# First version of a hand-synchronised pre-LN attention plus top-2 mixture-of-experts kernel: a step-pipelined attention schedule over shared PSUM banks, followed by a looped expert phase

A Trainium2 kernel in raw Bass, reviewed for correctness before it was run.

## The reference

~~~python
import numpy as np
import jax
import jax.numpy as jnp
def _softmax(x, axis=-1):
    return jax.nn.softmax(x, axis=axis)
def _gelu(x):
    return jax.nn.gelu(x, approximate=True)
def _silu(x):
    return jax.nn.silu(x)
def _sigmoid(x):
    return jax.nn.sigmoid(x)
def _layernorm(x, axis=-1, eps=1e-05):
    m = jnp.mean(x, axis=axis, keepdims=True)
    v = jnp.var(x, axis=axis, keepdims=True)
    return (x - m) / jnp.sqrt(v + eps)
def _scatter_add(tgt, idx, src, axis=0):
    return tgt.at[idx].add(src)
def _segment_sum(src, seg, n):
    return jax.ops.segment_sum(src, seg, n)
kernel_name = 'mk_seq_preln_d1_jaxref_r8_f7ae14'
def setup_inputs(seed: int=0):
    np.random.seed(seed)
    _w = jnp.asarray
    def _L0_attn_setup():
        import jax, jax.numpy as jnp
        import numpy as np
        DIM = 128
        HEADS = 16
        NEG = 10000000000.0
        def split_heads(v, heads):
            b, s, d = v.shape
            hd = d // heads
            v = v.reshape(b, s, hd, heads)
            return jnp.transpose(v, (0, 3, 1, 2))
        def merge_heads(v):
            b, h, s, hd = v.shape
            v = jnp.transpose(v, (0, 2, 3, 1))
            return v.reshape(b, s, h * hd)
        key = jax.random.key(seed)
        kx, kq, kk, kv, ko = jax.random.split(key, 5)
        x = jax.random.normal(kx, (2, 256, DIM), dtype=jnp.float32)
        qw = 0.05 * jax.random.normal(kq, (DIM, DIM), dtype=jnp.float32)
        kw = 0.05 * jax.random.normal(kk, (DIM, DIM), dtype=jnp.float32)
        vw = 0.05 * jax.random.normal(kv, (DIM, DIM), dtype=jnp.float32)
        ow = 0.05 * jax.random.normal(ko, (DIM, DIM), dtype=jnp.float32)
        return {'x': x, 'qw': qw, 'kw': kw, 'vw': vw, 'ow': ow}
    _L0_attn_in = _L0_attn_setup()
    def _L0_ffn_setup():
        import jax, jax.numpy as jnp
        import numpy as np
        D_MODEL, D_FF, N_EXPERTS, TOP_K = (128, 512, 8, 2)
        B, S = (2, 256)
        key = jax.random.key(seed)
        ks = jax.random.split(key, 7)
        scale = 0.02
        return {'x': jax.random.normal(ks[0], (B, S, D_MODEL), dtype=jnp.float32), 'W1': jax.random.normal(ks[1], (N_EXPERTS, D_MODEL, D_FF), dtype=jnp.float32) * scale, 'b1': jnp.zeros((N_EXPERTS, D_FF), dtype=jnp.float32), 'W2': jax.random.normal(ks[2], (N_EXPERTS, D_FF, D_MODEL), dtype=jnp.float32) * scale, 'b2': jnp.zeros((N_EXPERTS, D_MODEL), dtype=jnp.float32), 'Wg': jax.random.normal(ks[3], (D_MODEL, N_EXPERTS), dtype=jnp.float32) * scale, 'bg': jnp.zeros((N_EXPERTS,), dtype=jnp.float32)}
    _L0_ffn_in = _L0_ffn_setup()
    _d = {'L0_attn_x': _L0_attn_in['x'], 'L0_attn_qw': _L0_attn_in['qw'], 'L0_attn_kw': _L0_attn_in['kw'], 'L0_attn_vw': _L0_attn_in['vw'], 'L0_attn_ow': _L0_attn_in['ow'], 'L0_ffn_W1': _L0_ffn_in['W1'], 'L0_ffn_b1': _L0_ffn_in['b1'], 'L0_ffn_W2': _L0_ffn_in['W2'], 'L0_ffn_b2': _L0_ffn_in['b2'], 'L0_ffn_Wg': _L0_ffn_in['Wg'], 'L0_ffn_bg': _L0_ffn_in['bg']}
    _x0 = _d['L0_attn_x']
    _d['L0_attn_x'] = jax.random.normal(jax.random.fold_in(jax.random.key(seed), 1), (4, 512, 128), dtype=_x0.dtype)
    del _x0
    return _d
def reference(L0_attn_x, L0_attn_qw, L0_attn_kw, L0_attn_vw, L0_attn_ow, L0_ffn_W1, L0_ffn_b1, L0_ffn_W2, L0_ffn_b2, L0_ffn_Wg, L0_ffn_bg):
    def _L0_attn_ref(x, qw, kw, vw, ow):
        import jax, jax.numpy as jnp
        import numpy as np
        DIM = 128
        HEADS = 16
        NEG = 10000000000.0
        def split_heads(v, heads):
            b, s, d = v.shape
            hd = d // heads
            v = v.reshape(b, s, hd, heads)
            return jnp.transpose(v, (0, 3, 1, 2))
        def merge_heads(v):
            b, h, s, hd = v.shape
            v = jnp.transpose(v, (0, 2, 3, 1))
            return v.reshape(b, s, h * hd)
        b, s, d = x.shape
        Q = split_heads(x @ qw, HEADS)
        K = split_heads(x @ kw, HEADS)
        V = split_heads(x @ vw, HEADS)
        score = jnp.einsum('bhqd,bhkd->bhqk', Q, K) / jnp.sqrt(jnp.float32(d))
        causal = jnp.tril(jnp.ones((1, 1, s, s), dtype=score.dtype))
        score = score - NEG * (1.0 - causal)
        weights = jax.nn.softmax(score, axis=-1)
        attn = jnp.einsum('bhqk,bhkd->bhqd', weights, V)
        return merge_heads(attn) @ ow
    def _L0_ffn_ref(x, W1, b1, W2, b2, Wg, bg):
        import jax, jax.numpy as jnp
        import numpy as np
        D_MODEL, D_FF, N_EXPERTS, TOP_K = (128, 512, 8, 2)
        B, S = (2, 256)
        Bx, Sx, d = x.shape
        E = W1.shape[0]
        logits = jnp.einsum('bsd,de->bse', x, Wg) + bg
        topk_scores, topk_idx = jax.lax.top_k(logits, TOP_K)
        topk_scores = jax.nn.softmax(topk_scores, axis=-1)
        tokens = x.reshape(-1, d)
        idx_flat = topk_idx.reshape(-1, TOP_K)
        sc_flat = topk_scores.reshape(-1, TOP_K)
        comb = (jax.nn.one_hot(idx_flat, E, dtype=x.dtype) * sc_flat[..., None]).sum(axis=1)
        h = jnp.einsum('td,edf->etf', tokens, W1) + b1[:, None, :]
        even = (jnp.arange(E) % 2 == 0)[:, None, None]
        a = jnp.where(even, jax.nn.gelu(h, approximate=False), jax.nn.silu(h))
        y = jnp.einsum('etf,efd->etd', a, W2) + b2[:, None, :]
        out = jnp.einsum('te,etd->td', comb, y)
        return out.reshape(Bx, Sx, d)
    x = L0_attn_x
    x = x + _L0_attn_ref(_layernorm(x, axis=-1), L0_attn_qw, L0_attn_kw, L0_attn_vw, L0_attn_ow)
    x = x + _L0_ffn_ref(_layernorm(x, axis=-1), L0_ffn_W1, L0_ffn_b1, L0_ffn_W2, L0_ffn_b2, L0_ffn_Wg, L0_ffn_bg)
    return x
_drawn_inputs = setup_inputs
def setup_inputs(seed=0):
    import zlib
    import numpy as np
    out = dict(_drawn_inputs(seed))
    spreads = {'L0_ffn_b1': (0.0, 0.461), 'L0_ffn_b2': (0.0, 0.1), 'L0_ffn_bg': (0.0, 0.1)}
    factors = {'L0_attn_qw': 8.0, 'L0_attn_kw': 8.0}
    for name, (base, spread) in spreads.items():
        noise = np.random.default_rng([zlib.crc32(name.encode()), seed]).standard_normal(out[name].shape)
        drawn = base * np.exp(spread * noise) if base else spread * noise
        out[name] = jnp.asarray(drawn.astype(out[name].dtype))
    for name, factor in factors.items():
        out[name] = (out[name] * factor).astype(out[name].dtype)
    return out
~~~

## The kernel

A first version; none has passed the check yet.

The kernel computes the whole layer in one program with explicit semaphores. Attention runs as 16 pipelined steps (four batches by four groups of four heads). Every engine walks one static `PLAN`, and all small PE products go through a single shared PSUM bank with a fill and a drain counter. Float32r hi/lo splits keep the fast matmuls accurate, and the row maximum is folded into the score matmul as an extra contraction row. The expert phase loops over expert pairs, overlapping the up product, activation, split and down product.

~~~python
from contextlib import ExitStack
import concourse.bass as bass
from concourse import mybir
F32 = mybir.dt.float32
F32R = mybir.dt.float32r
BF16 = mybir.dt.bfloat16
ALU = mybir.AluOpType
ACT = mybir.ActivationFunctionType
AX_X = mybir.AxisListType.X
P = 128
BATCHES, SEQ = 4, 512
TILES = SEQ // P
HEADS, HD = 16, 8
R = 4
GROUPS = HEADS // R
STEPS = BATCHES * GROUPS
EXPERTS, FF = 8, 512
FT = FF // P
SCALE = float(P) ** -0.5
EPS = 1e-5
MASKED = -1e30
LAG = 3
UNITS = BATCHES * FT
PT_WIDTH = [SEQ - P * j for j in range(TILES)]
PT_AT = [R * sum(PT_WIDTH[:j]) for j in range(TILES)]
PT_SIZE = R * sum(PT_WIDTH)
SHIFTED = [(0, (0, 1)), (0, (2, 3)), (1, (0, 1)), (1, (2, 3)), (2, (0, 1, 2, 3)), (3, (0, 1, 2, 3))]
NSH = len(SHIFTED)
LAST_UNIT = {0: 1, 1: 3, 2: 4, 3: 5}
SCORES = [(r, t) for r in range(R) for t in range(TILES)]
NSC = len(SCORES)
SHIFTED_SLOT = {0: 0, 3: 1, 5: 2, 8: 3, 11: 4, 13: 5}
PV_SLOT = {2: 0, 6: 1, 10: 2, 12: 3}
FIRST_STEP, END_STEP = -4, 4 * (BATCHES - 1) + 9
def batch_at(n, offset):
    b, rest = divmod(n - offset, GROUPS)
    return b if rest == 0 and 0 <= b < BATCHES else None
def plan(n):
    valid = lambda k: 0 <= k < STEPS
    events = []
    def per_batch(name, offset):
        b = batch_at(n, offset)
        if b is not None:
            events.append((name, b, None))
    per_batch("ln2_normalise", 7)
    per_batch("ln1_stats", -4)
    if valid(n + 1):
        events.append(("max_transpose", n + 1, None))
    for slot in range(NSC):
        if valid(n + 2):
            events.append(("scores", n + 2, slot))
        if valid(n) and slot in SHIFTED_SLOT:
            events.append(("shifted", n, SHIFTED_SLOT[slot]))
        if valid(n - 1) and slot in PV_SLOT:
            events.append(("pv", n - 1, PV_SLOT[slot]))
        if slot == 1:
            per_batch("q_project", -3)
            per_batch("x2_transpose", 7)
        if slot == 3:
            per_batch("k_project", -3)
        if slot == 4 and valid(n - 2):
            events.append(("out_transpose", n - 2, None))
        if slot == 6:
            per_batch("ln1_normalise", -4)
        if slot == 8:
            per_batch("attn_transpose", 6)
        if slot == 9:
            per_batch("gate", 7)
        if slot == 13:
            per_batch("gate_finish", 7)
        if slot == 11:
            per_batch("weight_transpose", 8)
        if slot == 14:
            per_batch("v_project", 0)
            per_batch("project", 6)
        if slot == 15:
            per_batch("x_transpose", -4)
    return events
PLAN = [e for n in range(FIRST_STEP, END_STEP) for e in plan(n)]
SHARED = ("max_transpose", "q_project", "k_project", "x2_transpose", "out_transpose", "attn_transpose",
          "gate", "weight_transpose", "v_project", "project", "x_transpose")
SHARED_USE = {(e[0], e[1]): i for i, e in enumerate([e for e in PLAN if e[0] in SHARED])}
def build(nc, x, qw, kw, vw, ow, W1, b1, W2, b2, Wg, bg, out):
    with ExitStack() as ctx:
        def sb(name, shape, dt=F32):
            return ctx.enter_context(nc.sbuf_tensor(name, shape, dt))
        def sem(name):
            return ctx.enter_context(nc.semaphore(name))
        q_planes = nc.dram_tensor("q_planes", (2, HEADS, 4, HD, SEQ), F32, kind="Internal").ap()
        k_planes = nc.dram_tensor("k_planes", (2, HEADS, 4, HD, SEQ), F32, kind="Internal").ap()
        weight_rows = nc.dram_tensor("weight_rows", (BATCHES, EXPERTS, SEQ), F32, kind="Internal").ap()
        ident = sb("ident", [P, P])
        causal = sb("causal", [P, SEQ])
        minus_half = sb("minus_half", [P, TILES])
        rank = sb("rank", [P, EXPERTS])
        plane_const = sb("plane_const", [P, 2, SEQ])
        qw_s, kw_s, vw_s, ow_s = (sb(n, [P, P]) for n in ("qw_s", "kw_s", "vw_s", "ow_s"))
        wg_s = sb("wg_s", [P, EXPERTS])
        bg_s = sb("bg_s", [P, EXPERTS])
        xs = sb("xs", [P, BATCHES, TILES, P])
        stats = sb("stats", [P, TILES, 6])
        moments = sb("moments", [P, TILES, 2])
        var_eps = sb("var_eps", [P, TILES])
        rstd = sb("rstd", [P, TILES])
        xn = sb("xn", [P, TILES, P])
        xn_t = sb("xn_t", [P, SEQ])
        q_hi, q_lo, k_hi, k_lo = (sb(n, [P, SEQ], F32R) for n in ("q_hi", "q_lo", "k_hi", "k_lo"))
        q_stack = sb("q_stack", [P, GROUPS, R, SEQ], F32R)
        k_stack = sb("k_stack", [P, GROUPS, SEQ], F32R)
        v_ones = sb("v_ones", [P, TILES, HEADS, 32])
        row_max = sb("row_max", [P, 2, R * TILES])
        neg_max = sb("neg_max", [R * TILES, 2, P], F32R)
        scratch = sb("scratch", [P, SEQ], BF16)
        p_t = sb("p_t", [P, 2, PT_SIZE])
        pv_s = sb("pv_s", [P, 2, SEQ])
        rsum = sb("rsum", [P, TILES, R])
        attn = sb("attn", [P, TILES, P])
        attn_t = sb("attn_t", [P, SEQ])
        x2n = sb("x2n", [P, TILES, P])
        x2n_t = sb("x2n_t", [P, SEQ])
        x_hi = sb("x_hi", [P, BATCHES, SEQ], F32R)
        x_lo = sb("x_lo", [P, BATCHES, SEQ], F32R)
        gate_f = sb("gate_f", [P, 8, TILES, EXPERTS])
        gate_s = sb("gate_s", [P, 9, TILES])
        weights = sb("weights", [P, EXPERTS, TILES])
        weights_t = sb("weights_t", [EXPERTS * TILES, P])
        w1_in = sb("w1_in", [P, 2, FF])
        w2_in = sb("w2_in", [P, 2, FT, P])
        w1_hi, w1_lo = (sb(n, [P, 2, FF], F32R) for n in ("w1_hi", "w1_lo"))
        w2_hi, w2_lo = (sb(n, [P, 2, FT, P], F32R) for n in ("w2_hi", "w2_lo"))
        b1_s = sb("b1_s", [P, 2, FT])
        b2_s = sb("b2_s", [P, 2])
        y_w = sb("y_w", [P, SEQ])
        acc = sb("acc", [P, BATCHES, SEQ])
        act_f = p_t[:, 0, 0:FT * SEQ].rearrange("p (f t) -> p f t", f=FT)
        weight_bc = p_t[:, 1, 0:2 * BATCHES * SEQ].rearrange("p (e t) -> p e t", e=2)
        act_hi = k_stack
        act_lo = q_stack[:, 0]
        bank_01 = ctx.enter_context(nc.psum_tensor("bank_01", [P, 2, SEQ], F32))
        bank_25 = ctx.enter_context(nc.psum_tensor("bank_25", [P, 4, SEQ], F32))
        bank_67 = ctx.enter_context(nc.psum_tensor("bank_67", [P, 2, SEQ], F32))
        ps_scores, ps_shifted = bank_01, bank_25
        ps_pv, ps_shared = bank_67[:, 0], bank_67[:, 1]
        ps_y, ps_h, ps_final = bank_01, bank_25, bank_67
        x0_loaded, x_loaded = sem("x0_loaded"), sem("x_loaded")
        w_loaded = sem("w_loaded")
        ident_ready, causal_ready, consts_ready = sem("ident_ready"), sem("causal_ready"), sem("consts_ready")
        stacks_cleared, v_cleared, acc_cleared = sem("stacks_cleared"), sem("v_cleared"), sem("acc_cleared")
        planes_cleared = sem("planes_cleared")
        dve_chain, pool_chain = sem("dve_chain"), sem("pool_chain")
        var_ready, rstd_ready = sem("var_ready"), sem("rstd_ready")
        xn_ready = sem("xn_ready")
        q_hi_ready, k_hi_ready = sem("q_hi_ready"), sem("k_hi_ready")
        planes_written = sem("planes_written")
        stack_loaded = [sem("stack_loaded_even"), sem("stack_loaded_odd")]
        max_loaded = [sem("max_loaded_even"), sem("max_loaded_odd")]
        scores_ready, max_done = sem("scores_ready"), sem("max_done")
        shared_filled, shared_drained = sem("shared_filled"), sem("shared_drained")
        shifted_ready, exp_done, causal_done = sem("shifted_ready"), sem("exp_done"), sem("causal_done")
        pv_done, pv_saved = sem("pv_done"), sem("pv_saved")
        x2n_ready, x2_split = sem("x2n_ready"), sem("x2_split")
        gap_ready, gap_exp = sem("gap_ready"), sem("gap_exp")
        weights_ready, weights_written = sem("weights_ready"), sem("weights_written")
        w12_loaded = [sem("w12_loaded_even"), sem("w12_loaded_odd")]
        aux_loaded = [sem("aux_loaded_even"), sem("aux_loaded_odd")]
        w12_split = sem("w12_split")
        h_ready = sem("h_ready")
        act_done = sem("act_done")
        lo_done = sem("lo_done")
        unit_done = sem("unit_done")
        y_free = sem("y_free")
        y_weighted, acc_done = sem("y_weighted"), sem("acc_done")
        final_ready, out_ready, out_stored = sem("final_ready"), sem("out_ready"), sem("out_stored")
        filled = lambda stage, n: SHARED_USE[stage, n] + 1
        drained = filled
        x_tiles = x.rearrange("b (t p) d -> p b t d", p=P)
        out_tiles = out.rearrange("b (t p) d -> p b t d", p=P)
        expert_of = lambda k: 2 * k if k < EXPERTS // 2 else 2 * (k - EXPERTS // 2) + 1
        block = ctx.enter_context(nc.Block())
        @block.sync
        def _(sp):
            sp.dma_start(xs[:, 0], x_tiles[:, 0]).then_inc(x0_loaded, 16)
            for dst, src in ((qw_s, qw), (kw_s, kw), (vw_s, vw), (ow_s, ow), (wg_s, Wg)):
                sp.dma_start(dst[:, :], src).then_inc(w_loaded, 16)
            sp.dma_start(bg_s[:, :], bg.rearrange("(a e) -> a e", a=1).to_broadcast([P, EXPERTS])).then_inc(w_loaded, 16)
            sp.wait_ge(consts_ready, 1)
            for par in range(2):
                for planes, c in ((q_planes, 0), (k_planes, 1)):
                    sp.dma_start(planes[par].rearrange("h c i t -> c h (i t)")[3],
                                 plane_const[:, c]).then_inc(planes_cleared, 16)
            sp.dma_start(xs[:, 1:], x_tiles[:, 1:]).then_inc(x_loaded, 16)
            def load_expert(k):
                e, slot = expert_of(k), k % 2
                if k >= 2:
                    sp.wait_ge(acc_done, BATCHES * (k - 1))
                sp.dma_start(w1_in[:, slot], W1[e]).then_inc(w12_loaded[slot], 16)
                sp.dma_start(w2_in[:, slot], W2[e].rearrange("(f p) d -> p f d", p=P)).then_inc(w12_loaded[slot], 16)
            def load_expert_aux(k):
                e, slot = expert_of(k), k % 2
                sp.dma_start(b1_s[:, slot], b1[e]).then_inc(aux_loaded[slot], 16)
                sp.dma_start(b2_s[:, slot:slot + 1], b2[e]).then_inc(aux_loaded[slot], 16)
                src = weight_rows[:, e]
                dst = weight_bc[:, slot].rearrange("p (b t) -> p b t", b=BATCHES)
                for b in range(BATCHES):
                    sp.dma_start(dst[:, b], src[b:b + 1].to_broadcast([P, SEQ])).then_inc(aux_loaded[slot], 16)
            def load_stacks(n):
                b, g = divmod(n, GROUPS)
                if n == 0:
                    sp.wait_ge(planes_cleared, 16 * 4)
                if n < GROUPS:
                    sp.wait_ge(stacks_cleared, n + 1)
                if g == 0:
                    sp.wait_ge(planes_written, 16 * 6 * (b + 1))
                if n >= GROUPS:
                    sp.wait_ge(shifted_ready, NSH * (n - GROUPS + 1))
                for r in range(R):
                    sp.dma_start(q_stack[32 * r:32 * r + 32, g, r].bitcast(F32),
                                 q_planes[b % 2][R * g + r].rearrange("c i t -> (c i) t"))\
                        .then_inc(stack_loaded[n % 2], 16)
                sp.dma_start(k_stack[:, g].bitcast(F32),
                             k_planes[b % 2][R * g:R * g + R].rearrange("r c i t -> (r c i) t"))\
                    .then_inc(stack_loaded[n % 2], 16)
            load_expert(0)
            load_expert(1)
            for stage, n, i in PLAN:
                if stage == "max_transpose":
                    sp.wait_ge(shared_drained, drained(stage, n))
                    for r in range(R):
                        row = 32 * r + 3 * HD
                        sp.dma_start(q_stack[row:row + 1, n % GROUPS, r].bitcast(F32),
                                     neg_max[r * TILES:(r + 1) * TILES, n % 2].bitcast(F32))\
                            .then_inc(max_loaded[n % 2], 16)
                if stage == "k_project":
                    b, par = n, n % 2
                    if b >= 2:
                        sp.wait_ge(stack_loaded[0], 16 * (R + 1) * 2 * (b - 1))
                        sp.wait_ge(stack_loaded[1], 16 * (R + 1) * 2 * (b - 1))
                    sp.wait_ge(shared_drained, drained("q_project", b))
                    q_dst = q_planes[par].rearrange("h c i t -> c h (i t)")
                    k_dst = k_planes[par].rearrange("h c i t -> c h (i t)")
                    for dst, src in ((q_dst[0], q_hi), (q_dst[1], q_hi), (q_dst[2], q_lo)):
                        sp.dma_start(dst, src[:, :].bitcast(F32)).then_inc(planes_written, 16)
                    sp.wait_ge(shared_drained, drained("k_project", b))
                    for dst, src in ((k_dst[0], k_hi), (k_dst[1], k_lo), (k_dst[2], k_hi)):
                        sp.dma_start(dst, src[:, :].bitcast(F32)).then_inc(planes_written, 16)
                    if b == 0:
                        load_stacks(0)
                if (stage, i) == ("scores", 5) and n + 1 < STEPS:
                    load_stacks(n + 1)
                if stage == "weight_transpose":
                    sp.wait_ge(shared_drained, drained(stage, n))
                    sp.dma_start(weight_rows[n].rearrange("e (q t) -> (e q) t", q=TILES), weights_t[:, :])\
                        .then_inc(weights_written, 16)
            sp.wait_ge(weights_written, 16 * BATCHES)
            sp.wait_ge(pv_done, STEPS)
            for k in range(EXPERTS):
                if k >= 2:
                    load_expert(k)
                load_expert_aux(k)
            for b in range(BATCHES):
                sp.wait_ge(out_ready, b + 1)
                sp.dma_start(out_tiles[:, b], xs[:, b]).then_inc(out_stored, 16)
            sp.wait_ge(out_stored, 16 * BATCHES)
        @block.tensor
        def _(pe):
            def shared(stage, n):
                if SHARED_USE[stage, n]:
                    pe.wait_ge(shared_drained, SHARED_USE[stage, n])
            pe.wait_ge(ident_ready, 1)
            for stage, n, i in PLAN:
                if stage == "scores":
                    r, t = SCORES[i]
                    unit = NSC * n + i
                    if i == 0:
                        pe.wait_ge(stack_loaded[n % 2], 16 * (R + 1) * (n // 2 + 1))
                    if unit >= 2:
                        pe.wait_ge(max_done, unit - 1)
                    width = max(P * (t + 1), 2 * P)
                    nc.tensor.matmul(ps_scores[:, unit % 2, 0:width],
                                     q_stack[:, n % GROUPS, r, t * P:(t + 1) * P],
                                     k_stack[:, n % GROUPS, 0:width], start=True, stop=True)\
                        .then_inc(scores_ready, 1)
                elif stage == "max_transpose":
                    shared(stage, n)
                    pe.wait_ge(max_done, NSC * (n + 1))
                    nc.tensor.transpose(ps_shared[0:R * TILES, 0:P], row_max[:, n % 2], ident[:, :])\
                        .then_inc(shared_filled, 1)
                elif stage == "shifted":
                    j, heads = SHIFTED[i]
                    unit = NSH * n + i
                    if i == 0:
                        pe.wait_ge(max_loaded[n % 2], 16 * R * (n // 2 + 1))
                    if unit >= 2:
                        pe.wait_ge(exp_done, unit - 1)
                    q0 = min(P * j, SEQ - 2 * P)
                    per_bank = len(heads) // 2
                    for at, r in enumerate(heads):
                        bank, col = 2 * (unit % 2) + at // per_bank, (at % per_bank) * (SEQ - q0)
                        last = nc.tensor.matmul(ps_shifted[:, bank, col:col + SEQ - q0],
                                                k_stack[:, n % GROUPS, j * P:(j + 1) * P],
                                                q_stack[:, n % GROUPS, r, q0:SEQ], start=True, stop=True,
                                                skip_group_check=True)
                    last.then_inc(shifted_ready, 1)
                elif stage == "pv":
                    j = i
                    pe.wait_ge(causal_done, TILES * n + j + 1)
                    if j == 0:
                        pe.wait_ge(shared_drained, drained("v_project", n // GROUPS))
                        if n:
                            pe.wait_ge(pv_saved, n)
                    for r in range(R):
                        at = PT_AT[j] + r * PT_WIDTH[j]
                        last = nc.tensor.matmul(ps_pv[32 * r:32 * r + 32, j * P:SEQ],
                                                v_ones[:, j, R * (n % GROUPS) + r],
                                                p_t[:, n % 2, at:at + PT_WIDTH[j]],
                                                start=(j == 0), stop=(j == TILES - 1), skip_group_check=True)
                    if j == TILES - 1:
                        last.then_inc(pv_done, 1)
                elif stage == "out_transpose":
                    shared(stage, n)
                    pe.wait_ge(pv_saved, n + 1)
                    for t in range(TILES):
                        last = nc.tensor.transpose(ps_shared[:, t * P:(t + 1) * P],
                                                   pv_s[:, n % 2, t * P:(t + 1) * P], ident[:, :])
                    last.then_inc(shared_filled, 1)
                elif stage in ("x_transpose", "attn_transpose", "x2_transpose"):
                    shared(stage, n)
                    ready, count, src = {"x_transpose": (xn_ready, n + 1, xn),
                                         "attn_transpose": (shared_drained, SHARED_USE[stage, n], attn),
                                         "x2_transpose": (x2n_ready, n + 1, x2n)}[stage]
                    pe.wait_ge(ready, count)
                    for t in range(TILES):
                        last = nc.tensor.transpose(ps_shared[:, t * P:(t + 1) * P], src[:, t], ident[:, :])
                    last.then_inc(shared_filled, 1)
                elif stage in ("q_project", "k_project"):
                    shared(stage, n)
                    if n == 0:
                        pe.wait_ge(w_loaded, 16 * 6)
                    w = qw_s if stage == "q_project" else kw_s
                    nc.tensor.matmul(ps_shared, w[:, :], xn_t[:, :], start=True, stop=True)\
                        .then_inc(shared_filled, 1)
                elif stage == "v_project":
                    shared(stage, n)
                    for t in range(TILES):
                        last = nc.tensor.matmul(ps_shared[:, t * P:(t + 1) * P], xn_t[:, t * P:(t + 1) * P],
                                                vw_s[:, :], start=True, stop=True, skip_group_check=True)
                    last.then_inc(shared_filled, 1)
                elif stage == "project":
                    shared(stage, n)
                    for t in range(TILES):
                        last = nc.tensor.matmul(ps_shared[:, t * P:(t + 1) * P], attn_t[:, t * P:(t + 1) * P],
                                                ow_s[:, :], start=True, stop=True, skip_group_check=True)
                    last.then_inc(shared_filled, 1)
                elif stage == "gate":
                    shared(stage, n)
                    for t in range(TILES):
                        last = nc.tensor.matmul(ps_shared[:, t * EXPERTS:(t + 1) * EXPERTS],
                                                x2n_t[:, t * P:(t + 1) * P], wg_s[:, :],
                                                start=True, stop=True, skip_group_check=True)
                    last.then_inc(shared_filled, 1)
                elif stage == "weight_transpose":
                    shared(stage, n)
                    pe.wait_ge(weights_ready, n + 1)
                    nc.tensor.transpose(ps_shared[0:EXPERTS * TILES, 0:P],
                                        weights[:, :, :].rearrange("p e t -> p (e t)"), ident[:, :])\
                        .then_inc(shared_filled, 1)
            def up(local, pair):
                unit = UNITS * 2 * pair + local
                k2, b, f = (local // UNITS) % 2, (local // FT) % BATCHES, local % FT
                if local % UNITS == 0:
                    pe.wait_ge(w12_split, 2 * pair + local // UNITS + 1)
                pe.wait_ge(act_done, 2 * unit + 2)
                cols = slice(f * P, (f + 1) * P)
                for i, (w, xx) in enumerate(((w1_hi, x_hi), (w1_hi, x_lo), (w1_lo, x_hi))):
                    last = nc.tensor.matmul(ps_h[:, f], w[:, k2, cols], xx[:, b], start=(i == 0), stop=(i == 2))
                last.then_inc(h_ready, 1)
            def down(local, pair):
                unit = UNITS * 2 * pair + local
                k2, b, f = local // UNITS, (local // FT) % BATCHES, local % FT
                pe.wait_ge(lo_done, unit + 1)
                if f == 0:
                    pe.wait_ge(y_free, 2 * BATCHES * pair + local // FT + 1)
                for i, (w, aa) in enumerate(((w2_hi, act_hi), (w2_hi, act_lo), (w2_lo, act_hi))):
                    last = nc.tensor.matmul(ps_y[:, (local // FT) % 2], w[:, k2, f], aa[:, f],
                                            start=(f == 0 and i == 0), stop=(f == FT - 1 and i == 2))
                last.then_inc(unit_done, 1)
            pe.wait_ge(x2_split, BATCHES)
            pe.wait_ge(exp_done, NSH * STEPS)
            pe.sem_inc(unit_done, FT)
            for local in range(LAG):
                up(local, 0)
            with pe.Fori(0, EXPERTS // 2 - 1) as pair:
                for local in range(2 * UNITS):
                    down(local, pair)
                    up(local + LAG, pair)
            for local in range(2 * UNITS):
                down(local, EXPERTS // 2 - 1)
                if local + LAG < 2 * UNITS:
                    up(local + LAG, EXPERTS // 2 - 1)
            for b in range(BATCHES):
                pe.wait_ge(acc_done, (EXPERTS - 1) * BATCHES + b + 1)
                if b >= 2:
                    pe.wait_ge(out_ready, b - 1)
                for t in range(TILES):
                    last = nc.tensor.transpose(ps_final[:, b % 2, t * P:(t + 1) * P],
                                               acc[:, b, t * P:(t + 1) * P], ident[:, :])
                last.then_inc(final_ready, 1)
        @block.scalar
        def _(act):
            def from_shared(stage, n, dst, src, signal=shared_drained, scale=1.0):
                act.wait_ge(shared_filled, filled(stage, n))
                nc.scalar.activation(dst, src, ACT.Copy, scale=scale).then_inc(signal, 1)
            for stage, n, i in PLAN:
                if stage == "max_transpose":
                    if n >= 2:
                        act.wait_ge(max_loaded[n % 2], 16 * R * (n // 2))
                    from_shared(stage, n, neg_max[:, n % 2], ps_shared[0:R * TILES, 0:P], scale=-1.0)
                elif stage == "shifted":
                    j, heads = SHIFTED[i]
                    unit = NSH * n + i
                    act.wait_ge(shifted_ready, unit + 1)
                    if i == 0 and n >= 2:
                        act.wait_ge(pv_done, n - 1)
                    width = PT_WIDTH[j]
                    at = PT_AT[j] + heads[0] * width
                    made = max(width, 2 * P)
                    banks = ps_shifted[:, 2 * (unit % 2):2 * (unit % 2) + 2]
                    if j < 2:
                        src = banks[:, :, 0:width]
                    else:
                        src = banks.rearrange("p k (h q) -> p (k h) q", q=made)[:, :, made - width:made]
                    nc.scalar.activation(
                        p_t[:, n % 2, at:at + len(heads) * width].rearrange("p (h q) -> p h q", q=width),
                        src, ACT.Exp, scale=SCALE).then_inc(exp_done, 1)
                elif stage == "pv" and i == TILES - 1:
                    act.wait_ge(pv_done, n + 1)
                    if n >= 2:
                        act.wait_ge(shared_filled, filled("out_transpose", n - 2))
                    nc.scalar.activation(pv_s[:, n % 2], ps_pv, ACT.Copy).then_inc(pv_saved, 1)
                elif stage == "x_transpose":
                    from_shared(stage, n, xn_t[:, :], ps_shared)
                elif stage == "q_project":
                    if n:
                        act.wait_ge(planes_written, 16 * 6 * n)
                    from_shared(stage, n, q_hi[:, :], ps_shared, q_hi_ready)
                elif stage == "k_project":
                    from_shared(stage, n, k_hi[:, :], ps_shared, k_hi_ready)
                elif stage == "v_project":
                    act.wait_ge(v_cleared, 2)
                    from_shared(stage, n, v_ones[:, :, :, 0:HD].rearrange("p t h i -> p t i h"),
                                ps_shared.rearrange("p (t i h) -> p t i h", t=TILES, i=HD))
                elif stage == "attn_transpose":
                    from_shared(stage, n, attn_t[:, :], ps_shared)
                elif stage == "x2_transpose":
                    if n:
                        act.wait_ge(x2_split, n)
                    from_shared(stage, n, x2n_t[:, :], ps_shared)
                elif stage == "gate":
                    act.wait_ge(gap_ready, n + 1)
                    nc.scalar.activation(gate_s[:, 5], gate_s[:, 4], ACT.Exp).then_inc(gap_exp, 1)
                elif stage == "weight_transpose":
                    if n:
                        act.wait_ge(weights_written, 16 * n)
                    from_shared(stage, n, weights_t[:, :], ps_shared[0:EXPERTS * TILES, 0:P])
            act.sem_inc(act_done, 2 * FT)
            for func, first in ((ACT.Gelu, 0), (ACT.Silu, EXPERTS // 4)):
                with act.Fori(first, first + EXPERTS // 4) as pair:
                    for local in range(2 * UNITS):
                        unit = UNITS * 2 * pair + local
                        slot, f = local // UNITS, local % FT
                        if local % UNITS == 0:
                            act.wait_ge(aux_loaded[slot], 16 * (2 + BATCHES) * (pair + 1))
                        act.wait_ge(h_ready, unit + 1)
                        act.wait_ge(unit_done, unit + 1)
                        for dst in (act_f, act_hi):
                            nc.scalar.activation(dst[:, f], ps_h[:, f], func, bias=b1_s[:, slot, f:f + 1])\
                                .then_inc(act_done, 1)
        @block.vector
        def _(dve):
            chain = [0]
            def link(ins):
                chain[0] += 1
                ins.then_inc(dve_chain, 1)
                dve.wait_ge(dve_chain, chain[0])
            nc.vector.memset(plane_const[:, 0], 0.0)
            nc.vector.memset(plane_const[:, 1], 1.0).then_inc(consts_ready, 1)
            def ln_stats(src):
                for t in range(TILES):
                    last = nc.vector.bn_stats(stats[:, t], src[:, t])
                link(last)
                for t in range(TILES):
                    last = nc.vector.bn_aggr(moments[:, t], stats[:, t])
                link(last)
                nc.vector.tensor_scalar(var_eps[:, :], moments[:, :, 1], EPS, None, ALU.add).then_inc(var_ready, 1)
            def ln_normalise(dst, src, ready, count):
                dve.wait_ge(rstd_ready, count)
                for t in range(TILES):
                    last = nc.vector.tensor_scalar(dst[:, t], src[:, t], moments[:, t, 0:1], rstd[:, t:t + 1],
                                                   ALU.subtract, ALU.mult)
                last.then_inc(ready, 1)
            per_expert = lambda s: s.unsqueeze(2).to_broadcast([P, TILES, EXPERTS])
            per_tile = lambda s: s[:, :].unsqueeze(1).to_broadcast([P, TILES, EXPERTS])
            def first_largest(values, top, chosen, equal, ranked, best):
                link(nc.vector.tensor_reduce(top, values, AX_X, ALU.max))
                link(nc.vector.tensor_tensor(equal, values, per_expert(top), ALU.is_equal))
                link(nc.vector.tensor_tensor(ranked, equal, per_tile(rank), ALU.mult))
                link(nc.vector.tensor_reduce(best, ranked, AX_X, ALU.max))
                link(nc.vector.tensor_tensor(chosen, ranked, per_expert(best), ALU.is_equal))
            logits, equal, ranked, first, others, second, part_1, part_2 = (gate_f[:, i] for i in range(8))
            top_1, best, top_2, _, gap, gap_e, total, share_1, share_2 = (gate_s[:, i] for i in range(9))
            normalised = 0
            for stage, n, i in PLAN:
                if stage == "ln1_stats":
                    dve.wait_ge(x_loaded, 16) if n else dve.wait_ge(x0_loaded, 16)
                    ln_stats(xs[:, n])
                elif stage == "ln1_normalise":
                    normalised += 1
                    if n:
                        dve.wait_ge(shared_filled, filled("x_transpose", n - 1))
                    ln_normalise(xn, xs[:, n], xn_ready, normalised)
                elif stage == "ln2_normalise":
                    normalised += 1
                    if n:
                        dve.wait_ge(shared_filled, filled("x2_transpose", n - 1))
                    ln_normalise(x2n, xs[:, n], x2n_ready, normalised)
                elif stage == "scores":
                    r, t = SCORES[i]
                    unit = NSC * n + i
                    if i == 0:
                        dve.wait_ge(causal_ready, 1)
                        if n >= 2:
                            dve.wait_ge(shared_filled, filled("max_transpose", n - 2))
                    dve.wait_ge(scores_ready, unit + 1)
                    width = P * (t + 1)
                    col = r * TILES + t
                    nc.vector.tensor_tensor_reduce(
                        out=scratch[:, 0:width], in0=ps_scores[:, unit % 2, 0:width],
                        in1=causal[:, SEQ - width:SEQ], scale=1.0, scalar=MASKED, op0=ALU.add, op1=ALU.max,
                        accum_out=row_max[:, n % 2, col:col + 1]).then_inc(max_done, 1)
                elif stage in ("q_project", "k_project"):
                    hi, lo, ready = (q_hi, q_lo, q_hi_ready) if stage == "q_project" else (k_hi, k_lo, k_hi_ready)
                    dve.wait_ge(ready, n + 1)
                    nc.vector.tensor_tensor(lo[:, :], ps_shared, hi[:, :].bitcast(F32), ALU.subtract)\
                        .then_inc(shared_drained, 1)
                elif stage == "out_transpose":
                    dve.wait_ge(shared_filled, filled(stage, n))
                    b, g = divmod(n, GROUPS)
                    if g == 0 and b:
                        dve.wait_ge(shared_filled, filled("attn_transpose", b - 1))
                    heads = ps_shared.rearrange("p (t r c) -> p t r c", t=TILES, c=32)
                    link(nc.vector.reciprocal(rsum[:, :, :], heads[:, :, :, HD]))
                    nc.vector.tensor_tensor(
                        attn[:, :, :].rearrange("p t (i g r) -> p t g r i", i=HD, g=GROUPS)[:, :, g],
                        heads[:, :, :, 0:HD], rsum[:, :, :].unsqueeze(3).to_broadcast([P, TILES, R, HD]),
                        ALU.mult).then_inc(shared_drained, 1)
                elif stage == "project":
                    dve.wait_ge(shared_filled, filled(stage, n))
                    flat = xs[:, n].rearrange("p t d -> p (t d)")
                    nc.vector.tensor_tensor(flat, ps_shared, flat, ALU.add).then_inc(shared_drained, 1)
                    dve.wait_ge(shared_drained, drained(stage, n))
                    ln_stats(xs[:, n])
                elif stage == "gate":
                    dve.wait_ge(shared_filled, filled(stage, n))
                    if n:
                        dve.wait_ge(weights_ready, n)
                    else:
                        dve.wait_ge(w_loaded, 16 * 6)
                    nc.vector.tensor_tensor(
                        logits, ps_shared[:, 0:TILES * EXPERTS].rearrange("p (t e) -> p t e", t=TILES),
                        per_tile(bg_s), ALU.add).then_inc(shared_drained, 1)
                    dve.wait_ge(shared_drained, drained(stage, n))
                    first_largest(logits, top_1, first, equal, ranked, best)
                    link(nc.vector.scalar_tensor_tensor(out=others, in0=first, scalar=MASKED, in1=logits,
                                                        op0=ALU.mult, op1=ALU.add))
                    first_largest(others, top_2, second, equal, ranked, best)
                    nc.vector.tensor_tensor(gap, top_2, top_1, ALU.subtract).then_inc(gap_ready, 1)
                elif stage == "gate_finish":
                    dve.wait_ge(gap_exp, n + 1)
                    link(nc.vector.tensor_scalar(total, gap_e, 1.0, None, ALU.add))
                    link(nc.vector.reciprocal(share_1, total))
                    link(nc.vector.tensor_tensor(share_2, gap_e, share_1, ALU.mult))
                    link(nc.vector.tensor_tensor(part_1, first, per_expert(share_1), ALU.mult))
                    link(nc.vector.tensor_tensor(part_2, second, per_expert(share_2), ALU.mult))
                    if n:
                        dve.wait_ge(shared_filled, filled("weight_transpose", n - 1))
                    nc.vector.tensor_tensor(weights[:, :, :].rearrange("p e t -> p t e"), part_1, part_2, ALU.add)\
                        .then_inc(weights_ready, 1)
            def split_lo(local, pair):
                f = local % FT
                dve.wait_ge(act_done, 2 * (2 * UNITS * pair + local + 1) + 2 * FT)
                nc.vector.tensor_tensor(act_lo[:, f], act_f[:, f], act_hi[:, f].bitcast(F32), ALU.subtract)\
                    .then_inc(lo_done, 1)
            def add_expert(q, pair):
                slot, b = q // BATCHES, q % BATCHES
                done = 2 * BATCHES * pair + q
                if q % BATCHES == 0:
                    dve.wait_ge(aux_loaded[slot], 16 * (2 + BATCHES) * (pair + 1))
                dve.wait_ge(unit_done, FT * (done + 1) + FT)
                nc.vector.scalar_tensor_tensor(
                    out=y_w[:, :], in0=ps_y[:, q % 2], scalar=b2_s[:, slot:slot + 1],
                    in1=weight_bc[:, slot, b * SEQ:(b + 1) * SEQ], op0=ALU.add, op1=ALU.mult).then_inc(y_free, 1)
                dve.wait_ge(y_free, done + 1 + 2)
                nc.vector.tensor_tensor(acc[:, b], acc[:, b], y_w[:, :], ALU.add).then_inc(acc_done, 1)
            def expert_pair(pair, last):
                for q in range(2 * BATCHES):
                    for local in range(FT * q + 1, FT * (q + 1) + 1):
                        if not (last and local == 2 * UNITS):
                            split_lo(local, pair)
                    add_expert(q, pair)
            dve.sem_inc(y_free, 2)
            dve.wait_ge(acc_cleared, 1)
            split_lo(0, 0)
            with dve.Fori(0, EXPERTS // 2 - 1) as pair:
                expert_pair(pair, False)
            expert_pair(EXPERTS // 2 - 1, True)
            for b in range(BATCHES):
                dve.wait_ge(final_ready, b + 1)
                flat = xs[:, b].rearrange("p t d -> p (t d)")
                nc.vector.tensor_tensor(flat, ps_final[:, b % 2], flat, ALU.add).then_inc(out_ready, 1)
        @block.gpsimd
        def _(pool):
            chain = [0]
            def link(ins):
                chain[0] += 1
                ins.then_inc(pool_chain, 1)
                pool.wait_ge(pool_chain, chain[0])
            link(nc.gpsimd.memset(minus_half[:, :], -0.5))
            link(nc.gpsimd.memset(ident[:, :], 0.0))
            nc.gpsimd.affine_select(out=ident[:, :], in_=ident[:, :], compare_op=ALU.not_equal, fill=1.0, base=0,
                                    pattern=[[-1, P]], channel_multiplier=1).then_inc(ident_ready, 1)
            link(nc.gpsimd.memset(causal[:, :], 0.0))
            tail = causal[:, SEQ - P:SEQ]
            nc.gpsimd.affine_select(out=tail, in_=tail, compare_op=ALU.is_ge, fill=MASKED, base=0,
                                    pattern=[[-1, P]], channel_multiplier=1).then_inc(causal_ready, 1)
            for g in range(GROUPS):
                nc.gpsimd.memset(q_stack[:, g].bitcast(F32), 0.0).then_inc(stacks_cleared, 1)
            nc.gpsimd.memset(v_ones[:, :, :, :], 0.0).then_inc(v_cleared, 1)
            pool.wait_ge(v_cleared, 1)
            nc.gpsimd.memset(v_ones[:, :, :, HD:HD + 1], 1.0).then_inc(v_cleared, 1)
            nc.gpsimd.iota(rank[:, :], [[-1, EXPERTS]], base=EXPERTS, channel_multiplier=0,
                           allow_small_or_imprecise_dtypes=True)
            nc.gpsimd.memset(acc[:, :, :], 0.0).then_inc(acc_cleared, 1)
            def split(src, hi, lo, signal):
                link(nc.gpsimd.tensor_scalar(hi, src, 1.0, 1.0, ALU.mult, ALU.mult))
                ins = nc.gpsimd.tensor_tensor(lo, src, hi.bitcast(F32), ALU.subtract)
                if signal is not None:
                    ins.then_inc(signal, 1)
            def split_expert(k):
                slot = k % 2
                pool.wait_ge(w12_loaded[slot], 16 * 2 * (k // 2 + 1))
                split(w1_in[:, slot], w1_hi[:, slot], w1_lo[:, slot], None)
                flat = lambda w: w[:, slot].rearrange("p f d -> p (f d)")
                split(flat(w2_in), flat(w2_hi), flat(w2_lo), w12_split)
            ln = 0
            for stage, n, i in PLAN:
                if stage in ("ln1_stats", "project"):
                    ln += 1
                    pool.wait_ge(var_ready, ln)
                    nc.gpsimd.tensor_tensor(rstd[:, :], var_eps[:, :], minus_half[:, :], ALU.pow)\
                        .then_inc(rstd_ready, 1)
                elif stage == "shifted":
                    j, heads = SHIFTED[i]
                    if LAST_UNIT[j] == i:
                        pool.wait_ge(exp_done, NSH * n + i + 1)
                        diag = p_t[:, n % 2, PT_AT[j]:PT_AT[j] + R * PT_WIDTH[j]].rearrange(
                            "p (h q) -> p h q", h=R)[:, :, 0:P]
                        nc.gpsimd.affine_select(out=diag, in_=diag, compare_op=ALU.is_ge, fill=0.0, base=0,
                                                pattern=[[0, R], [1, P]], channel_multiplier=-1)\
                            .then_inc(causal_done, 1)
                elif stage == "x2_transpose":
                    pool.wait_ge(shared_drained, drained(stage, n))
                    split(x2n_t[:, :], x_hi[:, n], x_lo[:, n], x2_split)
                    if n < 2:
                        split_expert(n)
            for k in range(2, EXPERTS):
                split_expert(k)
def kernel(L0_attn_x, L0_attn_qw, L0_attn_kw, L0_attn_vw, L0_attn_ow,
           L0_ffn_W1, L0_ffn_b1, L0_ffn_W2, L0_ffn_b2, L0_ffn_Wg, L0_ffn_bg):
    import numpy as np
    import concourse.bacc as bacc
    from concourse.bass_utils import run_bass_kernel_spmd
    by_head = lambda w: np.asarray(w).reshape(P, HD, HEADS).transpose(0, 2, 1).reshape(P, P)
    arrays = {
        "x": L0_attn_x, "qw": by_head(L0_attn_qw), "kw": by_head(L0_attn_kw), "vw": L0_attn_vw, "ow": L0_attn_ow,
        "W1": L0_ffn_W1,
        "b1": np.asarray(L0_ffn_b1).reshape(EXPERTS, FT, P).transpose(0, 2, 1),
        "W2": L0_ffn_W2,
        "b2": np.asarray(L0_ffn_b2).reshape(EXPERTS, P, 1),
        "Wg": L0_ffn_Wg, "bg": L0_ffn_bg,
    }
    arrays = {name: np.ascontiguousarray(a) for name, a in arrays.items()}
    nc = bacc.Bacc("TRN2", target_bir_lowering=False, num_devices=1)
    args = [nc.dram_tensor(name, a.shape, F32, kind="ExternalInput").ap() for name, a in arrays.items()]
    out = nc.dram_tensor("out", (BATCHES, SEQ, P), F32, kind="ExternalOutput").ap()
    build(nc, *args, out)
    result = run_bass_kernel_spmd(nc, [arrays], core_ids=[0])
    return result.results[0]["out"]
~~~

## The check

The check is the build for the chip, then a run in the instruction-level simulator with its race detector on. The run must end, and the outputs must be finite and agree with the reference within bounds. The ways it can end:

A. it passes
B. a data race: two accesses to the same memory (SBUF, PSUM or DRAM) that nothing orders, a PSUM bank conflict among them
C. a semaphore race: a wait that different increments can meet, or an increment or clear that is not ordered with a wait and can change what the wait sees
D. deadlock or hang: instructions wait on each other for ever, whether the build finds the cycle, the simulator stops, or the run times out
E. NaN or inf turns up in an output or on the way
F. wrong values: finite, but they differ from the reference by more than the check allows
G. a read of memory that was never written or still holds another tile's data, or an access out of bounds
H. the build refuses the kernel: no space, an operand or instruction that the hardware rules do not allow, or a check of the builder such as low-precision accumulation
I. the chip stops the program with an error

## The review, before the run

**Space.** The SBUF tensors sum to about 187,000 bytes per partition, under the usable size. PSUM takes 2 + 4 + 2 banks, exactly eight.

**Scores and row maximum.** PE reuses a score bank after `pe.wait_ge(max_done, unit - 1)`, which is correct for two buffers. `row_max` is guarded by `filled("max_transpose", n - 2)`, and `neg_max` by `max_loaded`. Safe.

**Stacks.** `load_stacks(n)` overwrites slot `n % 4` after `shifted_ready >= NSH * (n - GROUPS + 1)`, so step n-4 has finished reading. Each parity counts 80 per load. Load n+2 is issued only after SP has waited for `max_transpose(n)` to drain, which implies load n landed. No mixed increments.

**Probabilities and PV.** `p_t[:, n % 2]` is rewritten after `pv_done >= n - 1`. The diagonal select waits for `exp_done`, and PE waits for `causal_done`. The four heads accumulate in separate PSUM quadrants, so each `start` clears only its own. Safe.

**LayerNorm.** `var_ready`, `rstd_ready` and `normalised` advance in the same order on DVE and Pool. Dependent DVE operations are linked. `rank` is covered by later Pool increments.

**`v_ones` and `xn_t`.** `v_project(b)` at slot 14 follows the last PV of the previous batch at slot 12 and precedes the next `x_transpose` at slot 15. Safe.

**Shared bank.** Every use has one fill and one drain. PE starts use k only after `shared_drained >= k`, so increments from ACT and DVE cannot be confused. The cost is strict: no drain may wait for a later fill.

**`attn`, the least trusted place.** It is a single buffer. DVE writes it in `out_transpose(n)` and PE reads it in `attn_transpose(b)`. To protect the old batch, the DVE branch has:

`if g == 0 and b: dve.wait_ge(shared_filled, filled("attn_transpose", b - 1))`

This wait stands before the multiply that increments `shared_drained`. In `plan`, `out_transpose(k)` is emitted at step k+2, slot 4. `attn_transpose(b)` is emitted at step 4b+6, slot 8. For k = 4 and b = 0, both fall in step 6, and the writer of the next batch comes first.

The shared uses, counted in order:
- Steps -4 to 1 take indices 0 to 9.
- Step 2 takes 10 and 11, and step 3 takes 12 and 13.
- Step 4 takes 14 to 17, and step 5 takes 18 to 21.
- Step 6 takes `max_transpose(7)` = 22, `out_transpose(4)` = 23 and `attn_transpose(0)` = 24.

PE fills `out_transpose(4)`, bringing `shared_filled` to 24. DVE passes its first wait (24), then waits for `filled("attn_transpose", 0)` = 25. PE reaches `attn_transpose(0)`, where `shared` waits for `shared_drained >= 24`. Only 23 drains have happened, and the 24th is the DVE multiply behind the blocked wait.

No other engine increments either counter at this point. ACT drains only what PE fills, and both streams run in order. This is the unsatisfiable set of waits that the Trainium skill's page on debugging hangs lists first. Every step-6 dependency before it is produced earlier in `PLAN`, so execution reaches this cycle. Dropping the wait would instead let batch 1 overwrite group 0 of batch 0. The read can be scheduled before slot 4 of step 6, or `attn` doubled.

**Expert phase.** The counts agree: `act_done` is offset by 8, `unit_done` by 4 and `y_free` by 2. The `p_t` aliases are taken after `pv_done` = 16 or its PE equivalent. It is never reached.

**Build doubts.** Some DMAs pair different shapes with equal element counts, such as `[1, 512]` from `[4, 128]` and `[16, 4096]` from `[128, 512]`. Float32r matmul operands are filled through F32 bitcasts. A refusal there would come before the hang. No pair of unordered accesses was found in the steps before step 6.

Chances: A 2%, B 3%, C 1%, D 84%, E 1%, F 1%, G 1%, H 6%, I 1%.

Forecast: D.

## The result

The version failed with a data race.

~~~text
RaceCondition: Single-core race (core 0)
WRITE(scratch) without proper synchronization with prior op WRITE(scratch) which is DVE instruction #18, but this WRITE is only synchronized with DVE instructions through #17.
Prior Instruction I-3527 : DVE TENSOR_TENSOR_REDUCE_ADD_MAX wait:S[scores_ready]>=1 out=[dt.bfloat16@scratch_set:[[512, 128], [1, 128]], dt.float32@row_max_set:[[32, 128], [1, 1]]] in=[dt.float32@bank_01_set:[[1024, 128], [1, 128]], dt.float32@causal_set+384:[[512, 128], [1, 128]], -1000000000000000000000000000000, 1] isa_opcode=174 verify=True op_name=TENSOR_TENSOR_REDUCE_ADD_MAX rd1_en=True subdim=0 shape=CustomDveShape.TTSS imm2=0.0 row=1 perf_max=0 stateful=False 
Current Instruction I-3529 : DVE TENSOR_TENSOR_REDUCE_ADD_MAX wait:S[scores_ready]>=2 out=[dt.bfloat16@scratch_set:[[512, 128], [1, 256]], dt.float32@row_max_set+1:[[32, 128], [1, 1]]] in=[dt.float32@bank_01_set+512:[[1024, 128], [1, 256]], dt.float32@causal_set+256:[[512, 128], [1, 256]], -1000000000000000000000000000000, 1] isa_opcode=174 verify=True op_name=TENSOR_TENSOR_REDUCE_ADD_MAX rd1_en=True subdim=0 shape=CustomDveShape.TTSS imm2=0.0 row=1 perf_max=0 stateful=False 
~~~

## The repair

A later version passed the same check. Against the failing version:

~~~diff
--- before.py
+++ after.py
@@ -31,7 +31,7 @@
 NSC = len(SCORES)
 SHIFTED_SLOT = {0: 0, 3: 1, 5: 2, 8: 3, 11: 4, 13: 5}
 PV_SLOT = {2: 0, 6: 1, 10: 2, 12: 3}
-FIRST_STEP, END_STEP = -4, 4 * (BATCHES - 1) + 9
+FIRST_STEP, END_STEP = -4, 4 * (BATCHES - 1) + 8
 def batch_at(n, offset):
     b, rest = divmod(n - offset, GROUPS)
     return b if rest == 0 and 0 <= b < BATCHES else None
@@ -42,7 +42,7 @@
         b = batch_at(n, offset)
         if b is not None:
             events.append((name, b, None))
-    per_batch("ln2_normalise", 7)
+    per_batch("ln2_normalise", 6)
     per_batch("ln1_stats", -4)
     if valid(n + 1):
         events.append(("max_transpose", n + 1, None))
@@ -55,7 +55,7 @@
             events.append(("pv", n - 1, PV_SLOT[slot]))
         if slot == 1:
             per_batch("q_project", -3)
-            per_batch("x2_transpose", 7)
+            per_batch("x2_transpose", 6)
         if slot == 3:
             per_batch("k_project", -3)
         if slot == 4 and valid(n - 2):
@@ -63,16 +63,16 @@
         if slot == 6:
             per_batch("ln1_normalise", -4)
         if slot == 8:
-            per_batch("attn_transpose", 6)
+            per_batch("attn_transpose", 5)
         if slot == 9:
-            per_batch("gate", 7)
+            per_batch("gate", 6)
         if slot == 13:
-            per_batch("gate_finish", 7)
+            per_batch("gate_finish", 6)
         if slot == 11:
-            per_batch("weight_transpose", 8)
+            per_batch("weight_transpose", 7)
         if slot == 14:
             per_batch("v_project", 0)
-            per_batch("project", 6)
+            per_batch("project", 5)
         if slot == 15:
             per_batch("x_transpose", -4)
     return events
@@ -110,7 +110,7 @@
         v_ones = sb("v_ones", [P, TILES, HEADS, 32])
         row_max = sb("row_max", [P, 2, R * TILES])
         neg_max = sb("neg_max", [R * TILES, 2, P], F32R)
-        scratch = sb("scratch", [P, SEQ], BF16)
+        scratch = sb("scratch", [P, 4, SEQ], BF16)
         p_t = sb("p_t", [P, 2, PT_SIZE])
         pv_s = sb("pv_s", [P, 2, SEQ])
         rsum = sb("rsum", [P, TILES, R])
@@ -531,10 +531,12 @@
                         if n >= 2:
                             dve.wait_ge(shared_filled, filled("max_transpose", n - 2))
                     dve.wait_ge(scores_ready, unit + 1)
+                    if unit >= 4:
+                        dve.wait_ge(max_done, unit - 3)
                     width = P * (t + 1)
                     col = r * TILES + t
                     nc.vector.tensor_tensor_reduce(
-                        out=scratch[:, 0:width], in0=ps_scores[:, unit % 2, 0:width],
+                        out=scratch[:, unit % 4, 0:width], in0=ps_scores[:, unit % 2, 0:width],
                         in1=causal[:, SEQ - width:SEQ], scale=1.0, scalar=MASKED, op0=ALU.add, op1=ALU.max,
                         accum_out=row_max[:, n % 2, col:col + 1]).then_inc(max_done, 1)
                 elif stage in ("q_project", "k_project"):
@@ -596,6 +598,7 @@
                 if q % BATCHES == 0:
                     dve.wait_ge(aux_loaded[slot], 16 * (2 + BATCHES) * (pair + 1))
                 dve.wait_ge(unit_done, FT * (done + 1) + FT)
+                dve.wait_ge(acc_done, done)
                 nc.vector.scalar_tensor_tensor(
                     out=y_w[:, :], in0=ps_y[:, q % 2], scalar=b2_s[:, slot:slot + 1],
                     in1=weight_bc[:, slot, b * SEQ:(b + 1) * SEQ], op0=ALU.add, op1=ALU.mult).then_inc(y_free, 1)
~~~

## Which parts matter

Each of these was run through the same check:

- the repair without its part at lines 34 to 34 (from `FIRST_STEP, END_STEP = -4, 4 * (BATCHES - 1) + 9`) of the failing version: passed the check
- the repair without its part at lines 534 to 534 (from `width = P * (t + 1)`) of the failing version: passed the check
- only the part of the repair at lines 113 to 113 (from `scratch = sb("scratch", [P, SEQ], BF16)`) of the failing version: was refused by the build ("IndexError: slice (Some(0), Some(128), None) for dimension 1 is out of range [0, 4] for [128, 4, 512] /   line 695, in kernel: build(nc, *args, out) /   line 478, in build: @block.vector")
- only the part of the repair at lines 537 to 599 (from `out=scratch[:, 0:width], in0=ps_scores[:, unit % 2, 0:width],`) of the failing version: was refused by the build ("IndexError: too many indices for AP: access pattern is 2-dimensional, but 3 were indexed /   line 696, in kernel: build(nc, *args, out) /   line 478, in build: @block.vector")
- the repair without its part at lines 45 to 45 (from `per_batch("ln2_normalise", 7)`) of the failing version: deadlocked ("DeadlockException: Deadlock detected! / simulate(): machine quiescent with 33 timeline(s) still parked — deadlock: /   core 0 I-1000: parked on DeviceAcquire { device: Engine { engine: PE, component: WAIT_STAGE }, role: OTHER, parts: DeviceParts { mask: 65535, mode: 0 } }")
- the repair without its part at lines 58 to 75 (from `per_batch("x2_transpose", 7)`) of the failing version: deadlocked ("DeadlockException: Deadlock detected! / simulate(): machine quiescent with 28 timeline(s) still parked — deadlock: /   core 0 I-200: parked on SemWait { wait: SyncWait { sync_type: semaphore, id: 125, ant_name: Some("shared_drained"), wait_mode: sem_ge_imm, wait_value: Some(27), wait_reg: None }, receive_overhead_ns: 0 }")

## Why

**The fault.** `scratch = sb("scratch", [P, SEQ], BF16)` is one buffer, and every score reduction writes it from column 0: `out=scratch[:, 0:width]`. Each reduction waits with `dve.wait_ge(scores_ready, unit + 1)`, which counts PE matmuls. No wait in the `scores` branch counts DVE's own completions.

PE's score-bank wait does not supply that order. Score matmul u waits for `max_done >= u - 1`, so reductions 0 to u-2 are finished when reduction u starts. Reduction u-1 is not covered. The two score banks let PE run one unit ahead, and the single `scratch` does not allow that. The same gap recurs between adjacent reductions wherever no other wait orders them; from one step's last reduction to the next step's first, PE's `max_done` wait in `max_transpose` does.

**The message.** DVE instructions up to the report count as follows:
- two memsets: 1 and 2
- four `bn_stats`: 3 to 6
- four `bn_aggr`: 7 to 10
- `var_eps`: 11
- four normalisations: 12 to 15
- the q and k subtractions: 16 and 17
- score unit 0: 18

The prior operation waits for `scores_ready` 1 and is unit 0. The current one waits for 2, writes `row_max_set+1`, and is unit 1. It is ordered after #17 because the k subtraction increments `shared_drained`. SP then writes the planes and loads the stacks, and PE's matmul follows. For `unit` 1 PE skips its `max_done` wait, so nothing orders #18 before #19.

**The cure.** Two lines work together: `scratch` gains a dimension of 4, and the output becomes `scratch[:, unit % 4, 0:width]`. Either part alone is refused by the build, because the shape and the index must change together. Units that share a slot are now four apart, and PE's existing wait already orders u after u-2. The overlap is really gone, not just hidden from the checker. By the same arithmetic two slots should be enough (not run).

The added `if unit >= 4: dve.wait_ge(max_done, unit - 3)` is redundant: the repair without it passed. It asks for reductions 0 to u-4, which is less than PE already guarantees.

**Other parts.** The schedule moves have nothing to do with this race, but they matter. Both runs that left some of them out got past the race and deadlocked.

- With `ln2_normalise` left at 7, PE waits for `x2n_ready` in `x2_transpose(0)` at step 6, slot 1. The DVE normalisation that would signal it comes later, at the start of step 7. It sits behind step-6 reductions whose matmuls come after PE's blocked point.
- With the later stages left at their old steps, DVE's `ln2_normalise(0)` opens step 6 and waits for `rstd_ready` 4. The fourth variance comes from `project(0)`, later on DVE itself, at slot 14 of step 6. The printed wait for 27 matches a wait for `max_transpose(8)`, shared use 26, to drain.

The failing version also contained a deadlock in the code. DVE's `out_transpose(4)`, step 6, slot 4, waits for the fill of `attn_transpose(0)`. PE issues that fill later, at slot 8, and only after DVE's own drain. The repair moves the read to step 5. No run has the old schedule with only the race repaired, so that cycle is shown by the code alone.

The `END_STEP` change only drops a step that the moves leave empty, and the repair without it passed.

**Not settled.** `dve.wait_ge(acc_done, done)` protects the reuse of `y_w`. It was grouped with the output index and never dropped alone. By the code, `unit_done` implies later `split_lo` completions, which come after the previous accumulation on DVE, so the wait looks redundant (not run).

## On a chip

No wrong result follows from this race: nothing in the code reads `scratch`, and each reduction's useful output goes to its own `row_max` column. The Trainium skill's page "VectorE: DVE Perf Modes" measures unsafe same-engine reads after writes, but gives no case of two writes. That the bytes do not matter rests on the code, so to this race only the checker objects.

## The review in hindsight

The step that went wrong is "Scores and row maximum", which closes with "Safe." It checks the score banks, `row_max` and `neg_max`, but not the other output of the same instruction, `scratch`. The review never discusses that tensor.

Later it says "No pair of unordered accesses was found in the steps before step 6." That claim needed every DVE destination to be checked. The review had already quoted `pe.wait_ge(max_done, unit - 1)` and found it "correct for two buffers". Applied to a tensor with one buffer, the same arithmetic leaves unit 1 unordered after unit 0, at step -2. The code also gave a hint: elsewhere DVE uses `link` to wait for its own completions.

The deadlock it described follows from the code, and its proposal to read `attn` before slot 4 of step 6 is what the repair does. It is a second fault, and the simulator stops long before reaching it. The mistake was to call it the first failure and give B only 3%.

## What to carry to other kernels

List every destination of an instruction, including the full-width output that is thrown away when only the accumulator is wanted, and count its buffers. If the producer may run one unit ahead, a single buffer written by consecutive instructions on DVE needs its own completion wait or an explicit drain, or enough slots that an existing wait orders each reuse. Program order on one engine did not satisfy the race detector. Finding a fault late in a schedule does not clear the earlier steps: finish checking them before naming the first failure.
